# A change to a kernel

A Trainium2 kernel in raw Bass. Each change is traced through the code before it is run; then its result is given, and at the end why.

## The inputs

From the reference program:

~~~python
kernel_name = 'mk_gps_d1_gnn_r32_877eb1'
~~~

The reference program's inputs, by name, type and shape:

~~~text
x: float32 [625, 768]
src: int32 [10625]
dst: int32 [10625]
L0_gnn_W1s: float32 [768, 768]
L0_gnn_b1s: float32 [768]
L0_gnn_W1d: float32 [768, 768]
L0_gnn_b1d: float32 [768]
L0_gnn_attn1: float32 [8, 96]
L0_gnn_ln1_w: float32 [768]
L0_gnn_ln1_b: float32 [768]
L0_gnn_Wos: float32 [768, 768]
L0_gnn_bos: float32 [768]
L0_gnn_Wod: float32 [768, 768]
L0_gnn_bod: float32 [768]
L0_gnn_attno: float32 [1, 768]
L0_gnn_lno_w: float32 [768]
L0_gnn_lno_b: float32 [768]
L0_mix_qkv_w: float32 [2304, 768]
L0_mix_qkv_b: float32 [2304]
L0_mix_proj_w: float32 [768, 768]
L0_mix_proj_b: float32 [768]
L0_mix_proj_mat: float32 [256, 64]
L0_ffn_gate_weight: float32 [8, 768]
L0_ffn_gate_bias: float32 [8]
L0_ffn_w1: float32 [8, 512, 768]
L0_ffn_w2: float32 [8, 768, 512]
L0_ffn_w3: float32 [8, 512, 768]
L0_ffn_sw1: float32 [512, 768]
L0_ffn_sw2: float32 [768, 512]
L0_ffn_sw3: float32 [512, 768]
~~~

## The kernel

This version passes the check below. Parts that the changes do not touch are left out, as marked.

~~~python
from contextlib import ExitStack
import concourse.bass as bass
from concourse import mybir
ACT = mybir.ActivationFunctionType
ALU = mybir.AluOpType
AX = mybir.AxisListType
F32 = mybir.dt.float32
F32R = mybir.dt.float32r
F16 = mybir.dt.float16
I32 = mybir.dt.int32
N = 625
P = 125
T = N // P
D = 768
KC = D // 128
HALF = D // 2
TP = 626
# ... lines 18 to 21 left out
HEADS1 = 8
DX = D + HEADS1
MH = 12
MD = 64
MF = 256
EXPERTS = 9
INTER = 512
# ... lines 29 to 32 left out
PIECE = 1536
def build(nc, x, src, dst, W1s, b1s, W1d, b1d, attn1, ln1_w, ln1_b, Wos, bos, Wod, bod, attno, lno_w,
          lno_b, qkv_wT, qk_bcols, v_brow, proj_wT, proj_b, proj_matT, gate_wT, gate_bias, moe_w, out):
    ctx = ExitStack()
    with ctx:
        def sem(name):
            return ctx.enter_context(nc.semaphore(name))
        def sb(name, shape, dt, stack=ctx):
            return stack.enter_context(nc.sbuf_tensor(name, shape, dt))
        def zone(tensors):
            with ExitStack() as here:
                return [sb(name, shape, dt, here) for name, shape, dt in tensors]
        def dram(name, shape):
            return nc.dram_tensor(name, shape, F32, kind="Internal").ap()
        WL = [DX, D + 1]
        table_src = [dram(f"table_src{l}", (N, WL[l])) for l in range(2)]
        table_dst = [dram(f"table_dst{l}", (N, WL[l])) for l in range(2)]
        HL = [HEADS1, 1]
        dense_logits = [dram(f"dense_logits{l}", (N * N, HL[l])) for l in range(2)]
        ident = sb("ident", [128, 128], F32)
# ... lines 53 to 63 left out
        stats = sb("stats", [P, T, 2, 6], F32)
        mv = sb("mv", [P, T, 2], F32)
        std = sb("std", [P, T], F32)
        rstd = sb("rstd", [P, T], F32)
        eps_ln = sb("eps_ln", [128, 1], F32)
# ... lines 69 to 71 left out
        mix_rden = sb("mix_rden", [P, T, MH], F32)
# ... lines 73 to 84 left out
        counts, rows = zone([("counts", [P, T, N], F32), ("rows", [P, 4, D], F32)])
        (hid,) = zone([("hid", [128, 2, IC, TP], F32R)])
        sb("zone_d", [128, T * N + 4 * D], F32)
        fs = sb("fs", [P, T, DX], F32)
        (wraw8,) = zone([("wraw8", [128, KC, HALF], F32)])
        xt = sb("xt", [128, T * D], F32)
        xt_v = xt[:, 0:KC * N].rearrange("p (k n) -> p k n", k=KC)
        x2 = xt[0:P, :].rearrange("p (t d) -> p t d", t=T)
        (at,) = zone([("at", [128, 2, KC, TP], F32R)])
        mix_qt, mix_kt, mix_v, mix_kp, mix_kv = zone([
# ... lines 95 to 101 stand in the diff
            ("wraw0", [128, KC, HALF], F32), ("wraw1", [128, KC, HALF], F32), ("fd_stage", [P, T, DX], F32)])
# ... lines 103 to 111 stand in the diff
            ("wp8", [128, 2, KC, HALF], F32R), ("wp9", [128, 2, KC, HALF], F32R)])
        wp, wraw = [wp0, wp1] * 4 + [wp8, wp9], [wraw0, wraw1] * 4 + [wraw8, wraw9]
        _, neg, elu_o_t, elu_m_t = zone([
            ("under_neg", [P, 6 * KC * HALF + T * DX], F32), ("neg", [P, N], F32),
            ("elu_o", [P, D], F32), ("elu_m", [P, D], F32)])
        dl2, dpt2, elu_o2, elu_m2 = zone([
            ("dl2", [P, T, N], F32), ("dpt2", [P, 4 * N], F32), ("elu_o2", [P, D], F32), ("elu_m2", [P, D], F32)])
        _, gnn, _, xf = zone([
            ("under_gnn", [P, 2 * G * DX], F32), ("gnn", [P, T, D], F32),
            ("under_xf", [P, 6 * 6 * INTER - 2 * G * DX - 2 * T * D], F32), ("xf", [P, T, D], F32)])
        (we,) = zone([("we", [128, 6, 6 * INTER], F32R)])
        _, eraw, silu = zone([("under_we", [128, 6 * 6 * INTER], F32), ("eraw", [128, 3, PIECE], F32),
                              ("silu", [128, 2, TP], F32)])
# ... lines 125 to 136 stand in the diff
        tables_written = sem("tables_written")
        pool_turn = sem("pool_turn")
        neg_ready, filled = sem("neg_ready"), sem("filled")
        gathered = [[sem(f"gathered{l}_{j}") for j in range(G)] for l in range(2)]
        ext_ready, z_ready, relu_ready = sem("ext_ready"), sem("z_ready"), sem("relu_ready")
# ... lines 142 to 145 left out
        dl_loaded = [[sem(f"dl_loaded{l}_{i}") for i in range((2, T)[l])] for l in range(2)]
# ... lines 147 to 149 left out
        pt_full = [sem(f"pt_full{l}") for l in range(2)]
        pt_copied = [sem(f"pt_copied{l}") for l in range(2)]
# ... lines 152 to 155 left out
        out_ready = [sem(f"out_ready{l}") for l in range(2)]
        mixc_loaded = sem("mixc_loaded")
        mixw_loaded = [sem(f"mixw_loaded{i}") for i in range(2)]
        mix_full, mix_used = sem("mix_full"), sem("mix_used")
# ... lines 160 to 166 stand in the diff
        e_hi, e_lo = sem("e_hi"), sem("e_lo")
        up_full, silu_done, hid_f, hid_hi, hid_lo = (sem(n) for n in
            ("up_full", "silu_done", "hid_f", "hid_hi", "hid_lo"))
        down_full, down_used = sem("down_full"), sem("down_used")
        out_stored = sem("out_stored")
        step = sem("step")
# ... lines 173 to 184 stand in the diff
        PT_SLOTS = 4
        AGG_LAG, COPY_LAG, NORM_LAG, ELU_LAG, OUT_LAG = 2, (3, 0), (4, 2), (5, 2), (6, 2)
        def row(v):
# ... lines 188 to 194 stand in the diff
                sp.dma_start(rows[:, slot, :], row(v)).then_inc(rows_loaded[name], 16)
            def load_half(q):
# ... lines 197 to 199 left out
                sp.dma_start(wraw[q][:, :, :], w.rearrange("(k p) n -> p k n", p=128)
                             [:, :, h * HALF:(h + 1) * HALF]).then_inc(raw_loaded[q % 2], 16)
# ... lines 202 to 207 left out
            sp.dma_start(gate_b[:, :], gate_bias.rearrange("(a d) -> a d", a=1).to_broadcast([P, 8])).then_inc(small_loaded, 16)
            sp.dma_start(gate_w_raw[:, :, :], gate_wT.rearrange("(k p) n -> p k n", p=128)).then_inc(small_loaded, 16)
            def fill(l, cs):
                for c in cs:
                    sp.dma_start(cell_rows[l][c].rearrange("p (h s) -> p h s", s=N),
                                 neg[:, :].unsqueeze(1).to_broadcast([P, HL[l], N])).then_inc(filled, 16)
            load_half(2)
            sp.wait_ge(neg_ready, 1)
            fill(0, (0,))
            load_half(3)
# ... lines 218 to 229 stand in the diff
                if l == 0:
                    sp.wait_ge(hot_used, ET)
                for c in range(T):
# ... lines 233 to 235 left out
                    if c >= 2:
                        sp.wait_ge(exp_ready[l], (c - 1) * HL[l])
                    sp.dma_start(dl1[c % 2][:, :], cell_rows[l][c]).then_inc(dl_loaded[l][c % 2], 16)
            store_tables(0)
            load_rows(0, ln1_w, 'ln1')
# ... lines 241 to 263 stand in the diff
                    sp.dma_start(mix_w[:, r % 2, :, s * 128:(s + 1) * 128], qkv_pairs[r][:, :, s, :]).then_inc(mixw_loaded[r % 2], 16)
# ... lines 265 to 271 stand in the diff
                sp.dma_start(eraw[:, q % 3, :], moe_w[bass.ds(e, 1) if not isinstance(e, int) else slice(e, e + 1), q, :, :]
                             .rearrange("a p n -> (a p) n")).then_inc(eraw_loaded[q % 3], 16)
# ... lines 274 to 283 left out
            sp.dma_start(out.rearrange("(t p) d -> p t d", p=P), x2).then_inc(out_stored, 16)
            sp.wait_ge(out_stored, 16)
        @block.gpsimd
        def _(pool):
            pool.memset(ident[:, :], 0.0).then_inc(const_ready, 1)
            pool.wait_ge(const_ready, 1)
            pool.affine_select(out=ident[:, :], in_=ident[:, :], compare_op=ALU.not_equal, fill=1.0, base=0,
                               pattern=[[-1, 128]], channel_multiplier=1).then_inc(const_ready, 1)
            pool.iota(iota_i[:, :], pattern=[[1, TP]], base=0, channel_multiplier=0).then_inc(const_ready, 1)
# ... lines 293 to 299 stand in the diff
                    pool.indirect_dma_start(
                        out=ring_s[:, j, 0:WL[l]], out_offset=None, in_=table_src[l],
# ... lines 302 to 305 left out
                def scatter(j):
                    pool.indirect_dma_start(
                        out=dense_logits[l], out_offset=bass.IndirectOffsetOnAxis(ap=idx_cur[:, j, 2:3], axis=0),
                        in_=logits[:, j, 0:HL[l]], in_offset=None).then_inc(scattered[l], 16)
# ... lines 310 to 329 left out
            pool.wait_ge(prep_done, 2)
            edges(1)
        @block.scalar
        def _(act):
            ticks = [0]
            def after(ins):
# ... lines 336 to 351 stand in the diff
                    if q >= 2:
# ... lines 353 to 361 stand in the diff
                one = slice(t, t + 1) if first else bass.ds(t, 1)
                if not first:
                    act.wait_ge(hot_used, t - G + 1)
                act.activation(hot_d[:, j, :], iota_h[0:P, :], ACT.Square, scale=0.25,
                               bias=dst_bias[:, one]).then_inc(hot_square, 1)
                act.wait_ge(hot_square, t + 1)
                act.activation(hot_d[:, j, :], hot_d[:, j, :], ACT.Relu, scale=-16.0, bias=1.0).then_inc(hot_d_ready, 1)
                act.wait_ge(z_ready, t + 1)
                act.activation(ring_s[:, j, 0:D], ring_s[:, j, 0:D], ACT.Relu, scale=0.8).then_inc(relu_ready, 1)
# ... lines 371 to 376 left out
            for c in range(T):
                act.copy(counts[:, c, 0:512], ps[0:P, c, :])
# ... lines 379 to 390 stand in the diff
                        act.wait_ge(max_ready[l], c + 1)
                    if l == 0:
                        if c >= 2:
                            act.wait_ge(pt_full[l], u - 2 * H + 1)
                        o, i = dl1[2 + c % 2][:, h, :], dl1[c % 2][:, :].rearrange("p (s h) -> p h s", h=H)[:, h, :]
                    else:
                        o = i = dl2[:, c, :]
                    act.activation(o, i, ACT.Exp, bias=mxv[:, c, h:h + 1]).then_inc(exp_ready[l], 1)
# ... lines 399 to 405 stand in the diff
                    if 0 <= v < H * T:
                        act.wait_ge(pt_full[l], v + 1)
# ... lines 408 to 410 left out
                        act.copy(pt[:, m * N:(m + 1) * N], pt_psum(v)).then_inc(pt_copied[l], 1)
                    c, rest = divmod(u - ELU_LAG[l] + 1, H)
                    if rest == 0 and 1 <= c <= T:
                        elu_m = (elu_m_t, elu_m2)[l][:, :]
# ... lines 415 to 437 stand in the diff
                    last = act.activation(dstt[:, m, c0:c1], ps[:, b, 0:c1 - c0], ACT.Identity,
                                          bias=qk_bias[:, which * KC + r:which * KC + r + 1])
                elif kind == "v":
# ... lines 441 to 446 left out
                elif kind == "qp":
                    c0, c1 = MIX_COLS[i % 2]
                    last = features(mix_qp[:, h, i // 2, c0:c1], ps[:, b, 0:c1 - c0])
                elif kind == "kv":
                    last = act.copy(mix_kv[:, h, :, :], ps[:, b, 0:2 * (MD + 1)].rearrange("p (m d) -> p m d", m=2))
# ... lines 452 to 465 stand in the diff
            def split_hi(e, qs):
                for q in qs:
                    act.wait_ge(eraw_loaded[q % 3], 32 * e + 16 * (q // 3 + 1))
                    m, h = q // 2, q % 2
                    act.copy(we[:, 2 * m, h * PIECE:(h + 1) * PIECE], eraw[:, q % 3, :]).then_inc(e_hi, 1)
            def expert(e, first):
# ... lines 472 to 477 left out
                for j in range(IC):
# ... lines 479 to 483 left out
                    act.activation(silu[:, j % 2, 314:TP], ps[:, a + 1, 0:312], ACT.Silu).then_inc(silu_done, 1)
                    act.wait_ge(hid_f, IC * e + j + 1)
                    act.copy(hid[:, 0, j, :], silu[:, j % 2, :]).then_inc(hid_hi, 1)
# ... lines 487 to 490 left out
        def _(dve):
            ticks = [0]
            def after(ins):
# ... lines 494 to 534 stand in the diff
                    dve.tensor_tensor(wp[q][:, 1, :, :], wraw[q][:, :, :], wp[q][:, 0, :, :].bitcast(F32),
                                      ALU.subtract).then_inc(w_lo, 1)
            def products_out(q, dest, bias_row, name, attention=False, tiles=range(T)):
                h = q % 2
                dve.wait_ge(rows_loaded[name], 48 if name == "gat1" else 32 if name == "gat2" else 16)
                for t in tiles:
                    u = 5 * q + t
                    dve.wait_ge(mm_full, u + 1)
                    dve.tensor_tensor(dest[:, t, h * HALF:(h + 1) * HALF], ps[0:P, u % 4, 0:HALF],
                                      rows[:, bias_row, h * HALF:(h + 1) * HALF], ALU.add).then_inc(mm_used, 1)
                    if attention:
                        dve.wait_ge(mm_used, u + 1)
# ... lines 547 to 557 left out
            dve.wait_ge(idx_loaded, 32)
            dve.wait_ge(const_ready, 3)
# ... lines 560 to 566 left out
            after(dve.memset(cw[:, :, 8:9], 1.0))
            after(dve.scalar_tensor_tensor(out=idx_all[:, :, 2], in0=dst_f[:, :], scalar=float(N), in1=src_f[:, :],
# ... lines 569 to 578 stand in the diff
            weights_lo([3])
            products_out(2, fd_stage, 1, "gat1", attention=True)
            products_out(3, fd_stage, 1, "gat1", attention=True)
            def edges_first():
                DH = D // HEADS1
                dve.wait_ge(prep_done, 1)
# ... lines 585 to 612 left out
            def edges_second():
# ... lines 614 to 616 left out
                def tile(i, j, first, base):
# ... lines 618 to 626 left out
                    dve.scalar_tensor_tensor(out=ring_d[:, j, 0:D], in0=ring_s[:, j, 0:D], scalar=0.0, in1=rows[:, 2, :],
                                             op0=ALU.max, op1=ALU.mult, accum_out=relu_dot[:, j:j + 1]).then_inc(step, 1)
                    dve.wait_ge(step, n + 2)
                    dve.tensor_tensor(logits[:, j, 0:1], relu_dot[:, j:j + 1], ring_s[:, j, D:D + 1], ALU.add).then_inc(edge_done[1], 1)
# ... lines 631 to 636 left out
                def divide():
                    dve.wait_ge(mix_used, len(MIX_STEPS))
# ... lines 639 to 647 stand in the diff
                    if n == DIV_AT:
                        divide()
# ... lines 650 to 656 stand in the diff
                for u in range(3 * G - DIV_AT - TR_AT - 2, 2 * T):
# ... lines 658 to 674 stand in the diff
                elu_o, elu_m = (elu_o_t[:, :], elu_m_t[:, :]) if l == 0 else (elu_o2[:, :], elu_m2[:, :])
                def maxima(c, h0, h1):
# ... lines 677 to 680 left out
                def negate(c):
                    dve.tensor_scalar(mxv[:, c, 0:H], mxv[:, c, 0:H], -1.0, None, ALU.mult).then_inc(max_ready[l], 1)
# ... lines 683 to 690 left out
                if l == 1:
                    for c in range(1, T):
                        after(maxima(c, 0, 1))
# ... lines 694 to 700 stand in the diff
                        if c + 1 < T and 1 <= h <= 4:
# ... lines 702 to 705 left out
                    if l == 1 and u == 0:
                        dve.memset(at[:, :, :, N:TP].bitcast(F32), 0.0)
                        dve.wait_ge(xagain_loaded, 16)
                        dve.wait_ge(mm_used, 50)
# ... lines 710 to 713 left out
                    c, rest = divmod(u - NORM_LAG[l] + 1, H)
# ... lines 715 to 737 left out
                    c, rest = divmod(u - OUT_LAG[l] + 1, H)
                    if rest == 0 and 1 <= c <= T:
# ... lines 740 to 742 left out
                        if l == 0:
                            last = dve.scalar_tensor_tensor(out=dest[:, c, :], in0=elu_m, scalar=-1.0, in1=elu_o,
                                                            op0=ALU.add, op1=ALU.add)
# ... lines 746 to 777 stand in the diff
            weights_lo([7])
            products_out(6, fd_stage, 1, "gat2", attention=True)
            products_out(7, fd_stage, 1, "gat2", attention=True)
            dve.memset(mix_v[:, :, :, :, MD:MD + 1], 1.0).then_inc(prep_done, 1)
            edges_second()
            dve.wait_ge(rows_loaded["ln2"], 32)
# ... lines 784 to 791 stand in the diff
                    m, h = q // 2, q % 2
                    part = slice(h * PIECE, (h + 1) * PIECE)
                    dve.tensor_tensor(we[:, 2 * m + 1, part], eraw[:, q % 3, :], we[:, 2 * m, part].bitcast(F32),
                                      ALU.subtract).then_inc(e_lo, 1)
# ... lines 796 to 852 left out
        def _(pe):
            def mm3(o, lt, r, start, stop):
# ... lines 855 to 873 stand in the diff
                    for k in range(KC):
                        last = mm3(ps[0:P, u % 4, 0:HALF],
                                   lambda s: at[:, s, k, t * P:(t + 1) * P],
# ... lines 877 to 887 stand in the diff
            pe.wait_ge(hot_d_ready, 1)
            cbanks = [(c, 0, 0, 512) for c in range(T)] + [(5 if c < 4 else 6, c * 113 if c < 4 else 0, 512, N) for c in range(T)]
# ... lines 890 to 900 left out
            with pe.Fori(1, NG) as i:
                for j in range(G):
# ... lines 903 to 921 stand in the diff
                        pe.wait_ge(probs_ready[l], u + 1)
                        if u >= 2:
                            pe.wait_ge(pt_copied[l], u - 1)
# ... lines 925 to 927 left out
                        last.then_inc(pt_full[l], 1)
                    v = u - AGG_LAG
                    if v >= 0:
                        c, h = divmod(v, H)
                        m = v % PT_SLOTS
                        pe.wait_ge(pt_copied[l], v + 1)
                        if h == 0 and c >= 2:
                            pe.wait_ge(elu_min[l], c - 1)
                        for part in range(1 if H > 1 else 2):
                            w = DH if H > 1 else HALF
                            col = h * DH + part * HALF
                            o = ps[0:P, 4 + 2 * (c % 2) + col // HALF, col % HALF:col % HALF + w]
                            for s in range(T):
                                last = pe.matmul(o, pt[:, m * N + s * P:m * N + (s + 1) * P], fs[:, s, col:col + w],
# ... lines 942 to 956 stand in the diff
            def emptied(kind, r, h):
                pe.wait_ge(mix_used, mix_count(kind, r, h))
            for n, (kind, r, h, i) in enumerate(MIX_STEPS):
# ... lines 960 to 995 left out
                else:
                    emptied("qp", r, h)
                    emptied("kv", r, h)
                    for t in range(T):
                        for f in range(2):
# ... lines 1001 to 1025 stand in the diff
            w2v = [we[:, 4 + s, :].rearrange("p (k d) -> p k d", d=D) for s in range(2)]
            def expert(e, first):
# ... lines 1028 to 1069 left out
MIX_STEPS = mixer_steps()
# ... lines 1071 to 1073 left out
def mix_bank(n):
    kind, _, h, _ = MIX_STEPS[n]
# ... lines 1076 to 1122 left out
~~~

## The check

Each version is built for the chip and then run in the instruction-level simulator with its race detector on. The run must end, and the outputs must be finite and agree with the reference within bounds. A version can fail by a data race, a semaphore race, a deadlock, NaN or inf, wrong values, a read of memory that it has not written, or a refusal by the build. The simulator fills memory that was never written with NaN and refuses most reads of bytes that still belong to an earlier tile.

## Change 1, to the kernel above

~~~diff
--- before.py
+++ after.py
@@ -95,7 +95,7 @@
             ("mix_qt", [128, 2, N], F32), ("mix_kt", [128, 2, N], F32), ("mix_v", [P, 2, T, 2, MD + 1], F32),
             ("mix_kp", [P, 2, T, MF], F32), ("mix_kv", [128, 2, 2, MD + 1], F32)])
         dl1 = zone([("dl_a", [P, N * 8], F32), ("dl_b", [P, N * 8], F32), ("de_a", [P, 8, N], F32),
-                    ("de_b", [P, 8, N], F32), ("dpt", [P, 40 * P], F32)])
+                    ("de_b", [P, 8, N], F32), ("under_raw", [P, 2 * KC * TP - 5000 + 1], F32), ("dpt", [P, 4 * N], F32)])
         sb("zone_a", [128, 2 * KC * TP], F32)
         wp0, wp1, wraw0, wraw1, fd_stage = zone([
             ("wp0", [128, 2, KC, HALF], F32R), ("wp1", [128, 2, KC, HALF], F32R),
@@ -103,9 +103,9 @@
         ring_s, ring_d, hot_s, hot_d = zone([
             ("ring_s", [P, G, DX], F32), ("ring_d", [P, G, DX], F32),
             ("hot_s", [P, G, TP], F16), ("hot_d", [P, G, TP], F16)])
-        _, mix_w, mix_out, pmt, v_row, mix_qp = zone([
+        _, mix_w, pmt, v_row, mix_out, mix_qp = zone([
             ("under_ring", [P, 2 * G * DX], F32), ("mix_w", [128, 2, KC, 3 * 128], F32),
-            ("mix_out", [P, T, MH, MD + 1], F32), ("pmt", [128, MF], F32), ("v_row", [1, D], F32),
+            ("pmt", [128, MF], F32), ("v_row", [1, D], F32), ("mix_out", [P, T, MH, MD + 1], F32),
             ("mix_qp", [128, 2, 2, N], F32)])
         _, wraw9, wp8, wp9 = zone([
             ("under_ring2", [P, 2 * G * DX], F32), ("wraw9", [128, KC, HALF], F32),
@@ -125,12 +125,13 @@
         sb("zone_c", [128, 6 * 6 * INTER + 3 * PIECE + 2 * TP - T * D], F32)
         b1 = sb("b1", [P, T, D], F32)
         ps = ctx.enter_context(nc.psum_tensor("ps", [128, 8, 512], F32))
-        x_loaded, idx_loaded, const_ready, prep_done = (sem(n) for n in
-            ("x_loaded", "idx_loaded", "const_ready", "prep_done"))
+        x_loaded = [sem(f"x_loaded{t}") for t in range(T)]
+        idx_loaded, const_ready, prep_done = (sem(n) for n in
+            ("idx_loaded", "const_ready", "prep_done"))
         small_loaded = sem("small_loaded")
         rows_loaded = {name: sem("rows_" + name) for name in ("gat1", "ln1", "attn2", "gat2", "ln2", "proj")}
         ln_var, ln_std, ln_done = sem("ln_var"), sem("ln_std"), sem("ln_done")
-        tr_full, tr_hi, tr_lo, xt_copied = sem("tr_full"), sem("tr_hi"), sem("tr_lo"), sem("xt_copied")
+        tr_full, tr_hi, tr_lo = sem("tr_full"), sem("tr_hi"), sem("tr_lo")
         raw_loaded = [sem(f"raw_loaded{i}") for i in range(2)]
         w_hi, w_lo = sem("w_hi"), sem("w_lo")
         mm_full, mm_used = sem("mm_full"), sem("mm_used")
@@ -160,7 +161,6 @@
         mixr_done = sem("mixr_done")
         mixo_done = sem("mixo_done")
         xagain_loaded, xagain_used = sem("xagain_loaded"), sem("xagain_used")
-        xf_ready, xf_full, xf_hi, xf_lo = sem("xf_ready"), sem("xf_full"), sem("xf_hi"), sem("xf_lo")
         gate_full, gate_exp, gate_done = sem("gate_full"), sem("gate_exp"), sem("gate_done")
         gw_hi, gw_lo = sem("gw_hi"), sem("gw_lo")
         eraw_loaded = [sem(f"eraw_loaded{i}") for i in range(3)]
@@ -173,12 +173,14 @@
         astep = sem("astep")
         def pt_psum(u):
             return ps[0:P, 2 * (u % 2):2 * (u % 2) + 2, :].rearrange("p a b -> p (a b)")[:, 512 - 4 * P:512 + P]
-        def xf_psum(c):
-            return (ps[:, 2 * (c % 2):2 * (c % 2) + 2, :].rearrange("p a b -> p (a b)")[:, 512 - 4 * P:512 + 2 * P]
+        def tr_psum(n, t):
+            b = (0 if n in (1, 3) else 4) + 2 * (t % 2)
+            return (ps[:, b:b + 2, :].rearrange("p a b -> p (a b)")[:, 512 - 4 * P:512 + 2 * P]
                     .rearrange("p (k n) -> p k n", k=KC))
+        def ln_count(n, t):
+            return n * T + t + 1 if n < 2 else 2 * T + 2 * t + (n - 2) + 1
         block = ctx.enter_context(nc.Block())
-        TR = KC
-        MM = 10
+        TABLES = 16 * 2 * T
         cell_rows = [dense_logits[l].rearrange("(t p s) h -> t p (s h)", t=T, p=P) for l in range(2)]
         weights = [W1s, W1d, Wos, Wod, proj_wT]
         half_of = [(w, h) for w in weights for h in range(2)]
@@ -188,7 +190,8 @@
             return v.rearrange("(a d) -> a d", a=1).to_broadcast([P, D])
         @block.sync
         def _(sp):
-            sp.dma_start(b1[:, :, :], x.rearrange("(t p) d -> p t d", p=P)).then_inc(x_loaded, 16)
+            for t in range(T):
+                sp.dma_start(b1[:, t, :], x[t * P:(t + 1) * P, :]).then_inc(x_loaded[t], 16)
             sp.dma_start(src_i[:, :], src.rearrange("(p t) -> p t", p=P)).then_inc(idx_loaded, 16)
             sp.dma_start(dst_i[:, :], dst.rearrange("(p t) -> p t", p=P)).then_inc(idx_loaded, 16)
             def load_rows(slot, v, name):
@@ -218,12 +221,11 @@
             fill(0, range(1, T))
             fill(1, range(T))
             def store_tables(l):
-                sp.wait_ge(mm_used, 20 * l + 10)
-                sp.wait_ge(ext_ready, 2 * T * l + T)
-                sp.dma_start(table_src[l].rearrange("(t p) d -> p t d", p=P), fs[:, :, 0:WL[l]]).then_inc(tables_written, 16)
-                sp.wait_ge(mm_used, 20 * l + 20)
-                sp.wait_ge(ext_ready, 2 * T * l + 2 * T)
-                sp.dma_start(table_dst[l].rearrange("(t p) d -> p t d", p=P), fd_stage[:, :, 0:WL[l]]).then_inc(tables_written, 16)
+                for n, (table, rows_of) in enumerate(((table_src[l], fs), (table_dst[l], fd_stage))):
+                    for t in range(T):
+                        sp.wait_ge(mm_used, 20 * l + 10 * n + 5 + t + 1)
+                        sp.wait_ge(ext_ready, (2 * l + n) * T + t + 1)
+                        sp.dma_start(table[t * P:(t + 1) * P, :], rows_of[:, t, 0:WL[l]]).then_inc(tables_written, 16)
             def load_logits(l):
                 sp.wait_ge(scattered[l], 16 * ET)
                 sp.wait_ge(edge_done[l], ET)
@@ -241,23 +243,25 @@
             load_rows(1, ln1_b, 'ln1')
             load_logits(0)
             load_rows(2, attno, 'attn2')
-            sp.wait_ge(ln_done, 2)
-            load_rows(0, bos, 'gat2')
-            load_rows(1, bod, 'gat2')
+            def load_gat2():
+                sp.wait_ge(ln_done, 2 * T)
+                load_rows(0, bos, 'gat2')
+                load_rows(1, bod, 'gat2')
+            sp.wait_ge(pt_full[0], 4 * HEADS1)
             for q in range(4, 8):
-                if q == 4:
-                    sp.wait_ge(out_ready[0], T)
                 load_half(q)
+                if q == 5:
+                    load_gat2()
             store_tables(1)
-            load_rows(0, lno_w, 'ln2')
-            load_rows(1, lno_b, 'ln2')
-            load_rows(3, proj_b, 'proj')
-            sp.wait_ge(tables_written, 64)
             sp.dma_start(pmt[0:MD, :], proj_matT).then_inc(mixc_loaded, 16)
             sp.dma_start(pmt[MD:128, :], proj_matT).then_inc(mixc_loaded, 16)
             sp.dma_start(v_row[:, :], v_brow).then_inc(mixc_loaded, 16)
             qkv_pairs = qkv_wT.rearrange("(k p) (s r m) -> r p k s m", p=128, s=3, m=128)
             for r in range(KC):
+                if r == 2:
+                    load_rows(0, lno_w, 'ln2')
+                    load_rows(1, lno_b, 'ln2')
+                    load_rows(3, proj_b, 'proj')
                 if r >= 2:
                     sp.wait_ge(mix_full, mix_count("v", r - 2, 0))
                 for s in range(3):
@@ -265,7 +269,7 @@
             sp.wait_ge(mix_full, mix_count("v", KC - 1, 0))
             load_half(8)
             load_half(9)
-            sp.wait_ge(tr_full, 3 * TR)
+            sp.wait_ge(tr_full, 3 * T)
             sp.dma_start(b1[:, :, :], x.rearrange("(t p) d -> p t d", p=P)).then_inc(xagain_loaded, 16)
             load_logits(1)
             def load_piece(e, q):
@@ -293,7 +297,7 @@
             pool.memset(eps_ln[:, :], LN_EPS).then_inc(const_ready, 1)
             pool.memset(neg[:, :], NEG).then_inc(neg_ready, 1)
             def edges(l):
-                pool.wait_ge(tables_written, 32 * (l + 1))
+                pool.wait_ge(tables_written, TABLES * (l + 1))
                 pool.wait_ge(prep_done, 1)
                 pool.wait_ge(filled, 160)
                 def gather(j):
@@ -336,16 +340,15 @@
                 ticks[0] += 1
                 ins.then_inc(astep, 1)
                 act.wait_ge(astep, ticks[0])
-            def ln_sqrt(n, ts=slice(0, T)):
-                act.wait_ge(ln_var, n + 1)
-                act.activation(std[:, ts], mv[:, ts, 1], ACT.Sqrt, bias=eps_ln[0:P, :]).then_inc(ln_std, 1)
-            def transposed_hi(n, keep=False):
-                for k in range(KC):
-                    u = n * TR + k
-                    a = 4 + 2 * (u % 2)
-                    act.wait_ge(tr_full, u + 1)
-                    act.copy(at[:, 0, k, 0:4 * P], ps[:, a, 0:4 * P])
-                    act.copy(at[:, 0, k, 4 * P:N], ps[:, a + 1, 0:P]).then_inc(tr_hi, 1)
+            def ln_sqrt(n, t):
+                act.wait_ge(ln_var, ln_count(n, t))
+                act.activation(std[:, t:t + 1], mv[:, t, 1:2], ACT.Sqrt, bias=eps_ln[0:P, :]).then_inc(ln_std, 1)
+            def transposed_hi(n, t):
+                cols = slice(t * P, (t + 1) * P)
+                act.wait_ge(tr_full, n * T + t + 1)
+                if n == 0:
+                    act.copy(xt_v[:, :, cols], tr_psum(n, t))
+                act.copy(at[:, 0, :, cols], tr_psum(n, t)).then_inc(tr_hi, 1)
             def weights_hi(qs):
                 for q in qs:
                     act.wait_ge(raw_loaded[q % 2], 16 * (q // 2 + 1))
@@ -353,9 +356,14 @@
                         act.wait_ge(mm_full, 5 * (q - 1))
                     act.copy(wp[q][:, 0, :, :], wraw[q][:, :, :]).then_inc(w_hi, 1)
             act.wait_ge(const_ready, 4)
-            ln_sqrt(0)
-            weights_hi([0, 1])
-            transposed_hi(0)
+            for t in range(T + 2):
+                if t < T:
+                    ln_sqrt(0, t)
+                if t == T:
+                    weights_hi([0])
+                if t >= 2:
+                    transposed_hi(0, t - 2)
+            weights_hi([1])
             weights_hi([2, 3])
             act.wait_ge(prep_done, 1)
             def relu(t, j, first=False):
@@ -379,12 +387,9 @@
                 b, o = (5, c * 113) if c < 4 else (6, 0)
                 last = act.copy(counts[:, c, 512:N], ps[0:P, b, o:o + 113])
             last.then_inc(counts_ready, 1)
-            def xf_transposed_hi(c):
-                act.wait_ge(xf_full, c + 1)
-                act.copy(at[:, 0, :, c * P:(c + 1) * P], xf_psum(c)).then_inc(xf_hi, 1)
             def dense(l):
                 H = HL[l]
-                pt = dl1[4] if l == 0 else dpt2
+                pt = dl1[5] if l == 0 else dpt2
                 def exps(u):
                     c, h = divmod(u, H)
                     if h == 0:
@@ -399,7 +404,7 @@
                 if l == 1:
                     for u in range(T):
                         exps(u)
-                for u in range(H * T + OUT_LAG[l]):
+                for u in range(H * T + OUT_LAG[l] + (2 if l == 0 else 0)):
                     if l == 0 and u < H * T:
                         exps(u)
                     v = u - COPY_LAG[l]
@@ -415,23 +420,30 @@
                         act.wait_ge(elu_min[l], c)
                         act.activation(elu_m, elu_m, ACT.Exp).then_inc(elu_exp[l], 1)
                         if l == 1:
-                            ln_sqrt(2 + 2 * (c - 1), slice(c - 1, c))
+                            ln_sqrt(2, c - 1)
                             if c >= 3:
-                                xf_transposed_hi(c - 3)
-                            ln_sqrt(3 + 2 * (c - 1), slice(c - 1, c))
+                                transposed_hi(3, c - 3)
+                            ln_sqrt(3, c - 1)
+                        elif c == T:
+                            transposed_hi(1, 0)
+                            transposed_hi(1, 1)
+                    c, rest = divmod(u - OUT_LAG[l], H)
+                    if l == 0 and rest == 0 and 1 <= c <= T:
+                        ln_sqrt(1, c - 1)
             dense(0)
-            ln_sqrt(1)
-            weights_hi([4, 5])
-            transposed_hi(1)
-            weights_hi([6, 7])
+            weights_hi([4])
+            for t in range(2, T):
+                transposed_hi(1, t)
+            weights_hi([5, 6, 7])
             act.wait_ge(edge_done[1], 1)
-            act.wait_ge(tables_written, 64)
             def features(o, src):
                 after(act.activation(o, src, ACT.Relu, scale=1.0 / 16))
                 return act.activation(o, o, ACT.Copy, bias=1e-3)
             for n, (kind, r, h, i) in enumerate(MIX_STEPS):
                 act.wait_ge(mix_full, n + 1)
                 b, m = mix_bank(n), r % 2
+                if (kind, r, h, i) == ("qp", 0, 0, 0):
+                    act.wait_ge(tables_written, 2 * TABLES)
                 if kind in ("q", "k"):
                     which, dstt = (0, mix_qt) if kind == "q" else (1, mix_kt)
                     c0, c1 = MIX_COLS[i]
@@ -452,14 +464,14 @@
                 else:
                     last = act.copy(mix_out[:, :, 2 * r + h, :], ps[0:P, b, 0:T * (MD + 1)].rearrange("p (t d) -> p t d", t=T))
                 last.then_inc(mix_used, 1)
-            act.wait_ge(mixo_done, 1)
+            for t in range(T):
+                transposed_hi(2, t)
             weights_hi([8, 9])
-            transposed_hi(2)
             act.wait_ge(small_loaded, 48)
             act.copy(gate_w_hi[:, :, :], gate_w_raw[:, :, :]).then_inc(gw_hi, 1)
             dense(1)
-            xf_transposed_hi(3)
-            xf_transposed_hi(4)
+            transposed_hi(3, 3)
+            transposed_hi(3, 4)
             act.wait_ge(gate_full, 1)
             act.activation(gate_s[:, :, :], ps[0:P, 7, 0:T * 8].rearrange("p (t e) -> p t e", t=T), ACT.Exp,
                            scale=-1.0).then_inc(gate_exp, 1)
@@ -494,41 +506,25 @@
                 ticks[0] += 1
                 ins.then_inc(step, 1)
                 dve.wait_ge(step, ticks[0])
-            def layer_norm(n, srct, dstt, wb=False):
-                for t in range(T):
-                    for h in range(2):
-                        last = dve.bn_stats(stats[:, t, h, :], srct[:, t, h * HALF:(h + 1) * HALF])
+            def ln_stats(t, src):
+                for h in range(2):
+                    last = dve.bn_stats(stats[:, t, h, :], src[:, h * HALF:(h + 1) * HALF])
                 after(last)
-                for t in range(T):
-                    last = dve.bn_aggr(mv[:, t, :], stats[:, t, :, :].rearrange("p a b -> p (a b)"))
-                last.then_inc(ln_var, 1)
-                dve.wait_ge(ln_std, n + 1)
-                after(dve.reciprocal(rstd[:, :], std[:, :]))
-                if wb:
-                    for s, op0, op1 in ((0, ALU.subtract, ALU.mult), (1, ALU.mult, ALU.add)):
-                        for t in range(T):
-                            last = dve.scalar_tensor_tensor(
-                                out=dstt[:, t, :], in0=(srct, dstt)[s][:, t, :],
-                                scalar=(mv[:, t, 0:1], rstd[:, t:t + 1])[s], in1=rows[:, s, :], op0=op0, op1=op1)
-                        if s == 0:
-                            after(last)
-                else:
-                    for t in range(T):
-                        last = dve.tensor_scalar(dstt[:, t, :], srct[:, t, :], mv[:, t, 0:1], rstd[:, t:t + 1],
-                                                 ALU.subtract, ALU.mult)
-                last.then_inc(ln_done, 1)
-                dve.wait_ge(ln_done, n + 1)
-            def transposed_lo(n):
-                for k in range(KC):
-                    u = n * TR + k
-                    a = 4 + 2 * (u % 2)
-                    dve.wait_ge(tr_hi, u + 1)
-                    if n == 0:
-                        dve.tensor_copy(xt_v[:, k, 0:4 * P], ps[:, a, 0:4 * P])
-                        dve.tensor_copy(xt_v[:, k, 4 * P:N], ps[:, a + 1, 0:P])
-                    dve.tensor_tensor(at[:, 1, k, 0:4 * P], ps[:, a, 0:4 * P], at[:, 0, k, 0:4 * P].bitcast(F32), ALU.subtract)
-                    dve.tensor_tensor(at[:, 1, k, 4 * P:N], ps[:, a + 1, 0:P], at[:, 0, k, 4 * P:N].bitcast(F32),
-                                      ALU.subtract).then_inc(tr_lo, 1)
+                dve.bn_aggr(mv[:, t, :], stats[:, t, :, :].rearrange("p a b -> p (a b)")).then_inc(ln_var, 1)
+            def ln_rstd(n, t):
+                dve.wait_ge(ln_std, ln_count(n, t))
+                after(dve.reciprocal(rstd[:, t:t + 1], std[:, t:t + 1]))
+            def normalise(t, src, dst):
+                return dve.tensor_scalar(dst, src, mv[:, t, 0:1], rstd[:, t:t + 1], ALU.subtract, ALU.mult)
+            def normalise_rows(t, v):
+                after(dve.scalar_tensor_tensor(out=v, in0=v, scalar=mv[:, t, 0:1], in1=rows[:, 0, :],
+                                               op0=ALU.subtract, op1=ALU.mult))
+                return dve.scalar_tensor_tensor(out=v, in0=v, scalar=rstd[:, t:t + 1], in1=rows[:, 1, :],
+                                                op0=ALU.mult, op1=ALU.add)
+            def transposed_lo(n, t):
+                cols = slice(t * P, (t + 1) * P)
+                dve.wait_ge(tr_hi, n * T + t + 1)
+                dve.tensor_tensor(at[:, 1, :, cols], tr_psum(n, t), at[:, 0, :, cols].bitcast(F32), ALU.subtract).then_inc(tr_lo, 1)
             def weights_lo(qs):
                 for q in qs:
                     dve.wait_ge(w_hi, q + 1)
@@ -569,10 +565,18 @@
                                            op0=ALU.mult, op1=ALU.add))
             dve.tensor_scalar(dst_bias[:, :], dst_f[:, :], -0.25, None, ALU.mult)
             first_indices()
-            dve.wait_ge(x_loaded, 16)
-            layer_norm(0, b1, b1)
-            weights_lo([0, 1])
-            transposed_lo(0)
+            for t in range(T + 2):
+                if t < T:
+                    dve.wait_ge(x_loaded[t], 16)
+                    ln_stats(t, b1[:, t, :])
+                if 1 <= t <= T:
+                    ln_rstd(0, t - 1)
+                    normalise(t - 1, b1[:, t - 1, :], b1[:, t - 1, :]).then_inc(ln_done, 1)
+                if t == T:
+                    weights_lo([0])
+                if t >= 2:
+                    transposed_lo(0, t - 2)
+            weights_lo([1])
             products_out(0, fs, 0, "gat1", attention=True)
             weights_lo([2])
             products_out(1, fs, 0, "gat1", attention=True)
@@ -639,9 +643,8 @@
                     dve.reciprocal(mix_rden[:, :, :], mix_out[:, :, :, MD]).then_inc(mixr_done, 1)
                     dve.wait_ge(mixr_done, 1)
                     for t in range(T):
-                        last = dve.tensor_tensor(b1[:, t, :].rearrange("p (h d) -> p h d", d=MD), mix_out[:, t, :, 0:MD],
-                                                 mix_rden[:, t, :].unsqueeze(2).to_broadcast([P, MH, MD]), ALU.mult)
-                    last.then_inc(mixo_done, 1)
+                        dve.tensor_tensor(b1[:, t, :].rearrange("p (h d) -> p h d", d=MD), mix_out[:, t, :, 0:MD],
+                                          mix_rden[:, t, :].unsqueeze(2).to_broadcast([P, MH, MD]), ALU.mult).then_inc(mixo_done, 1)
                 DIV_AT, TR_AT = 2, 4
                 for n in range(3 * G):
                     tile(NG - 3 + n // G, n % G, False, base)
@@ -650,7 +653,8 @@
                     if n in (DIV_AT + 2, DIV_AT + 3):
                         weights_lo([8 + n - DIV_AT - 2])
                     if n == DIV_AT + TR_AT:
-                        transposed_lo(2)
+                        for t in range(T):
+                            transposed_lo(2, t)
                     if n > DIV_AT + TR_AT + 1:
                         u = n - DIV_AT - TR_AT - 2
                         products_out(8 + u // T, x2, 3, "proj", tiles=(u % T,))
@@ -658,17 +662,6 @@
                     products_out(8 + u // T, x2, 3, "proj", tiles=(u % T,))
                 ticks[0] = base + 2 * ET
             edges_first()
-            def chunk_norm(n, c, src):
-                for h in range(2):
-                    last = dve.bn_stats(stats[:, c, h, :], src[:, h * HALF:(h + 1) * HALF])
-                after(last)
-                dve.bn_aggr(mv[:, c, :], stats[:, c, :, :].rearrange("p a b -> p (a b)")).then_inc(ln_var, 1)
-                dve.wait_ge(ln_std, n + 1)
-                after(dve.reciprocal(rstd[:, c:c + 1], std[:, c:c + 1]))
-            def xf_transposed_lo(c):
-                dve.wait_ge(xf_hi, c + 1)
-                cols = slice(c * P, (c + 1) * P)
-                dve.tensor_tensor(at[:, 1, :, cols], xf_psum(c), at[:, 0, :, cols].bitcast(F32), ALU.subtract).then_inc(xf_lo, 1)
             def dense(l, dest):
                 H = HL[l]
                 DH = D // H
@@ -694,7 +687,7 @@
                         negate(c)
                     for u in range(T):
                         probs(u)
-                for u in range(H * T + OUT_LAG[l]):
+                for u in range(H * T + OUT_LAG[l] + (2 if l == 0 else 0)):
                     if l == 0 and u < H * T:
                         c, h = divmod(u, H)
                         probs(u)
@@ -746,32 +739,39 @@
                         else:
                             last = dve.tensor_tensor(dest[:, c, :], elu_m, elu_o, ALU.add)
                         last.then_inc(out_ready[l], 1)
+                        dve.wait_ge(out_ready[l], c + 1)
                         if l == 1:
                             finish(c)
-                dve.wait_ge(out_ready[l], T)
+                        else:
+                            ln_stats(c, b1[:, c, :])
+                    if l == 0 and u in (H * T + 4, H * T + 6):
+                        transposed_lo(1, (u - H * T - 4) // 2)
+                    c, rest = divmod(u - OUT_LAG[l] - 1, H)
+                    if l == 0 and rest == 0 and 1 <= c <= T:
+                        if c == 1:
+                            dve.wait_ge(rows_loaded["ln1"], 32)
+                        ln_rstd(1, c - 1)
+                        normalise_rows(c - 1, b1[:, c - 1, :]).then_inc(ln_done, 1)
             def finish(c):
-                dve.wait_ge(out_ready[1], c + 1)
                 o = gnn[:, c, :]
-                chunk_norm(2 + 2 * c, c, o)
-                after(dve.scalar_tensor_tensor(out=o, in0=o, scalar=mv[:, c, 0:1], in1=rows[:, 0, :],
-                                               op0=ALU.subtract, op1=ALU.mult))
-                after(dve.scalar_tensor_tensor(out=o, in0=o, scalar=rstd[:, c:c + 1], in1=rows[:, 1, :],
-                                               op0=ALU.mult, op1=ALU.add))
+                ln_stats(c, o)
+                ln_rstd(2, c)
+                after(normalise_rows(c, o))
                 after(dve.tensor_tensor(x2[:, c, :], x2[:, c, :], o, ALU.add))
                 if c >= 2:
-                    xf_transposed_lo(c - 2)
-                chunk_norm(3 + 2 * c, c, x2[:, c, :])
-                dve.tensor_scalar(xf[:, c, :], x2[:, c, :], mv[:, c, 0:1], rstd[:, c:c + 1],
-                                  ALU.subtract, ALU.mult).then_inc(xf_ready, 1)
+                    transposed_lo(3, c - 2)
+                ln_stats(c, x2[:, c, :])
+                ln_rstd(3, c)
+                normalise(c, x2[:, c, :], xf[:, c, :]).then_inc(ln_done, 1)
             dve.wait_ge(counts_ready, 1)
             dve.wait_ge(scattered[0], 16 * ET)
             first_indices()
             dense(0, b1)
-            dve.wait_ge(rows_loaded["ln1"], 32)
-            layer_norm(1, b1, b1, wb=True)
-            weights_lo([4, 5])
+            weights_lo([4])
+            for t in range(2, T):
+                transposed_lo(1, t)
+            weights_lo([5])
             dve.wait_ge(rows_loaded["attn2"], 16)
-            transposed_lo(1)
             products_out(4, fs, 0, "gat2", attention=True)
             weights_lo([6])
             products_out(5, fs, 0, "gat2", attention=True)
@@ -784,8 +784,8 @@
             dve.wait_ge(gw_hi, 1)
             dve.tensor_tensor(gate_w_lo[:, :, :], gate_w_raw[:, :, :], gate_w_hi[:, :, :].bitcast(F32), ALU.subtract).then_inc(gw_lo, 1)
             dense(1, gnn)
-            xf_transposed_lo(3)
-            xf_transposed_lo(4)
+            transposed_lo(3, 3)
+            transposed_lo(3, 4)
             def split_lo(e, qs):
                 for q in qs:
                     dve.wait_ge(e_hi, 6 * e + q + 1)
@@ -855,19 +855,22 @@
                 pe.matmul(o, lt(0), r(0), start=start, stop=False)
                 pe.matmul(o, lt(0), r(1), start=False, stop=False)
                 return pe.matmul(o, lt(1), r(0), start=False, stop=stop)
-            def transposes(n, srct):
+            def transposes(n, t, src):
+                if n == 2:
+                    pe.wait_ge(mixo_done, t + 1)
+                else:
+                    pe.wait_ge(ln_done, (n - (n == 3)) * T + t + 1)
+                if t >= 2:
+                    pe.wait_ge(tr_lo, n * T + t - 1)
+                elif n in (1, 3):
+                    pe.wait_ge(pt_copied[n // 2], HL[n // 2] * T)
                 for k in range(KC):
-                    u = n * TR + k
-                    a = 4 + 2 * (u % 2)
-                    if u >= 2:
-                        pe.wait_ge(tr_lo, u - 1)
-                    for t in range(T):
-                        o = ps[:, a, t * P:(t + 1) * P] if t < 4 else ps[:, a + 1, 0:P]
-                        last = pe.transpose(o, srct[:, t, k * 128:(k + 1) * 128], ident[0:P, 0:P])
-                    last.then_inc(tr_full, 1)
-            def products(q):
+                    last = pe.transpose(tr_psum(n, t)[:, k, :], src[:, t, k * 128:(k + 1) * 128], ident[0:P, 0:P])
+                last.then_inc(tr_full, 1)
+            def products(q, n):
                 pe.wait_ge(w_lo, q + 1)
                 for t in range(T):
+                    pe.wait_ge(tr_lo, n * T + t + 1)
                     u = 5 * q + t
                     if u >= 4:
                         pe.wait_ge(mm_used, u - 3)
@@ -877,11 +880,10 @@
                                    lambda s: wp[q][:, s, k, :], k == 0, k == KC - 1)
                     last.then_inc(mm_full, 1)
             pe.wait_ge(const_ready, 2)
-            pe.wait_ge(ln_done, 1)
-            transposes(0, b1)
-            pe.wait_ge(tr_lo, TR)
+            for t in range(T):
+                transposes(0, t, b1)
             for q in range(4):
-                products(q)
+                products(q, 0)
             pe.wait_ge(mm_used, 20)
             pe.wait_ge(prep_done, 1)
             pe.wait_ge(hot_ready, 1)
@@ -903,19 +905,10 @@
                     pe.wait_ge(hot_ready, G * i + j + 1)
                     pe.wait_ge(hot_d_ready, G * i + j + 1)
                     count(j, False)
-            def xf_transposes(c):
-                pe.wait_ge(xf_ready, c + 1)
-                if c >= 2:
-                    pe.wait_ge(xf_lo, c - 1)
-                else:
-                    pe.wait_ge(pt_copied[1], T)
-                for k in range(KC):
-                    last = pe.transpose(xf_psum(c)[:, k, :], xf[:, c, k * 128:(k + 1) * 128], ident[0:P, 0:P])
-                last.then_inc(xf_full, 1)
             def dense(l):
                 H = HL[l]
                 DH = D // H
-                pt = dl1[4] if l == 0 else dpt2
+                pt = dl1[5] if l == 0 else dpt2
                 for u in range(H * T + AGG_LAG):
                     if u < H * T:
                         c, h = divmod(u, H)
@@ -942,15 +935,14 @@
                                                  start=s == 0, stop=s == T - 1)
                         last.then_inc(agg_full[l], 1)
                         if l == 1 and c >= 2:
-                            xf_transposes(c - 2)
+                            transposes(3, c - 2, xf)
             pe.wait_ge(counts_ready, 1)
             dense(0)
-            pe.wait_ge(out_ready[0], T)
-            pe.wait_ge(ln_done, 2)
-            transposes(1, b1)
-            pe.wait_ge(tr_lo, 2 * TR)
+            for t in range(T):
+                transposes(1, t, b1)
+            pe.wait_ge(tr_lo, 2 * T)
             for q in range(4, 8):
-                products(q)
+                products(q, 1)
             pe.wait_ge(mm_used, 40)
             pe.wait_ge(prep_done, 3)
             pe.wait_ge(mixc_loaded, 48)
@@ -1001,25 +993,24 @@
                             last = pe.matmul(ps[0:P, b, t * (MD + 1):(t + 1) * (MD + 1)], mix_qp[:, h, f, t * P:(t + 1) * P],
                                              mix_kv[:, h, f, :], start=f == 0, stop=f == 1)
                 last.then_inc(mix_full, 1)
-            pe.wait_ge(mixo_done, 1)
-            transposes(2, b1)
-            pe.wait_ge(tr_lo, 3 * TR)
+            for t in range(T):
+                transposes(2, t, b1)
             for q in (8, 9):
-                products(q)
+                products(q, 2)
             pe.wait_ge(mm_used, 50)
             dense(1)
             def gate_product(t):
-                pe.wait_ge(xf_lo, t + 1)
+                pe.wait_ge(tr_lo, 3 * T + t + 1)
                 for k in range(KC):
                     last = mm3(ps[0:P, 7, t * 8:(t + 1) * 8], lambda s: at[:, s, k, t * P:(t + 1) * P],
                                lambda s: (gate_w_hi, gate_w_lo)[s][:, k, :], k == 0, k == KC - 1)
                 return last
-            xf_transposes(3)
+            transposes(3, 3, xf)
             pe.wait_ge(gw_lo, 1)
             pe.wait_ge(elu_min[1], 4)
             for t in range(3):
                 gate_product(t)
-            xf_transposes(4)
+            transposes(3, 4, xf)
             gate_product(3)
             gate_product(4).then_inc(gate_full, 1)
             w13 = [[we[:, 2 * m + s, :].rearrange("p (k i) -> p k i", i=INTER) for s in range(2)] for m in range(2)]
~~~

### Trace

1. The hunks, in order:
   - dl1 zone: a spacer `under_raw` goes in, and `dpt` becomes 4*N wide as dl1[5].
   - Mixer zone: `pmt` and `v_row` move before `mix_out`.
   - Semaphores: `x_loaded` per tile; `xt_copied` and the `xf_*` set go.
   - `tr_psum(n, t)` takes banks 0-3 for n in (1, 3) and banks 4-7 otherwise. `ln_count` and `TABLES` = 160 are new.
   - SP: x and the tables move per tile. Weight halves 4-7 load after pt_full[0] ≥ 32. The wait on 64 tables goes.
   - Pool: waits on `TABLES`.
   - ACT: `ln_sqrt` and `transposed_hi` work per tile. In the tail, `weights_hi([8, 9])` moves after the n=2 transposes.
   - DVE: per-tile norms and `transposed_lo`; per-tile `mixo_done`.
   - PE: `transposes(n, t, src)`; `products(q, n)`.

2. dl1 overlay, in floats from the start of `at`. `at` is 0..7512, wp0 ..12120, wp1 ..16728, wraw0 ..19032, wraw1 ..21336, fd_stage ..25216. The dl1 parts are dl_a 0..5000, dl_b ..10000, de_a ..15000, de_b ..20000, spacer 2513, and dpt from 22520 to 25020. Does the early load of half 4 or 5 hit live data? wraw0 and wraw1 meet only de_b, used for c = 1 and 3. `sp.wait_ge(pt_full[0], 4 * HEADS1)` means the transposes of c = 3 have been done by PE. dpt lies above wraw1. The four slots of 625 fill exactly 2500. This closes.

3. Does writing `at` inside dense(0) hit dl_a or dl_b? ACT reaches `transposed_hi(1, 0)` at u = 44, after its own exps for u < 40. Those exps had waited on `max_ready` for each tile, so the DVE maxima are over as well. DVE writes its half only after `tr_hi`. This closes.

4. Layer norm 1 counts, H = 8, OUT_LAG 6. DVE statistics run at u = 8c+5 (last 45), the ACT square root at 8c+6 (last 46) and the DVE normalisation at 8c+7 (last 47); the loops run to 47. `ln_count(1, t)` gives 6..10. PE `transposes(1, 0)` waits for ln_done 6 and pt_copied[0] 40, and t = 1 needs ln_done 7. Neither needs `tr_lo`, so ACT passes u = 44. DVE at 44 and 46 does `transposed_lo` for t = 0 and 1. At t = 2 PE waits for tr_lo 6, which is the first of these. After the loop both ACT and DVE take weight 4, then t = 2..4, then weight 5: the same order on both sides. No cycle.

5. The n = 0 loop: ACT does `weights_hi([0])` at t = 5 before `transposed_hi(0, 3)`, and DVE does `weights_lo([0])` at t = 5 before `transposed_lo(0, 3)`. PE at t = 3 needs tr_lo 2, which DVE posts at its t = 3. The orders match. The banks are 4-7, apart from the products' banks 0-3. The Trainium skill's PSUM page names two engines on one bank and quadrant as the collision; `tr_hi` before each low-half read and `tr_lo` before each rewrite keep the three engines apart here.

6. Mixer overlay. The value of G is left out. mix_out and mix_qp may cover fd_stage while it is stored; ACT waits for `2 * TABLES` = 320 before the first qp output. The pmt and v_row loads follow `mm_used` 40, so wraw and wp readers are done. Whether mix_w and v_row stay below fd_stage depends on the unseen G.

7. The n = 2 stage on ACT, after the mixer steps, is:
   `for t in range(T): transposed_hi(2, t)` and then `weights_hi([8, 9])`.
   `transposed_hi(2, t)` waits for `tr_full` ≥ 10 + t + 1: 11, 12, 13, 14, 15. Weight pieces 0-7 have put w_hi at 8.

8. PE in the n = 2 stage: t = 0 waits for mixo_done 1, t = 1 for 2. For t = 2 the line `pe.wait_ge(tr_lo, n * T + t - 1)` asks for 11. After n = 0 and n = 1, tr_lo stands at 10. So PE posts tr_full 11 and 12 and then needs the low half of tile 0 of this stage.

9. DVE in `edges_second`: DIV_AT = 2, TR_AT = 4. At n = 2 `divide()` posts five mixo_done. At n = 4, `if n in (DIV_AT + 2, DIV_AT + 3): weights_lo([8 + n - DIV_AT - 2])` calls weights_lo([8]), whose first line is `dve.wait_ge(w_hi, q + 1)`, that is w_hi ≥ 9. `transposed_lo(2, t)` comes only at n = 6.

10. Can DVE pass n = 4? w_hi 9 comes only from ACT's `weights_hi([8, 9])`, which stands behind all five `transposed_hi(2, t)`. ACT passes t = 0 and 1, then waits for tr_full 13 at t = 2. That needs PE's t = 2, which waits for tr_lo 11. That increment comes from DVE's `transposed_lo(2, 0)` at n = 6, behind the wait at n = 4. DVE waits for ACT, ACT for PE, PE for DVE. The Trainium skill's PSUM page calls the ScalarE and VectorE queues strict FIFO, so neither engine can reach its later instruction. The old ACT order put `weights_hi([8, 9])` before `transposed_hi(2)`, and the same DVE order met it.

11. Could another line release it? `tr_lo` is incremented only in `transposed_lo`, and the printed code raises `w_hi` only in `weights_hi`. SP does not help: in the printed lines its load of halves 8 and 9 waits only on the mixer, but a loaded raw buffer does not move ACT past tile 2. More bufs of PSUM are not in play, since tiles 0 and 2 share banks 4-5.

12. Remaining places: `tr_full` ≥ 15 before b1 is reloaded is correct in count but never reached. The n = 3 counts (ln_done 10 + t + 1, tr_lo 15 + t - 1) agree with their posts. Of the faults, the three-way wait of step 10 is independent of timing; the overlay question on G stays only possible. The forecast is a hang in the second layer's edge phase, with DVE waiting for w_hi 9, ACT for tr_full 13 and PE for tr_lo 11.

Verdict before the run: it deadlocks (chance of passing: 3 in 100).

### Result

The version deadlocked.

~~~text
DeadlockException: Deadlock detected!
simulate(): machine quiescent with 21 timeline(s) still parked — deadlock:
  core 0 I-1563: parked on SemWait { wait: SyncWait { sync_type: semaphore, id: 118, ant_name: Some("tr_full"), wait_mode: sem_ge_imm, wait_value: Some(13), wait_reg: None }, receive_overhead_ns: 8 }
  core 0 I-202: parked on SemWait { wait: SyncWait { sync_type: semaphore, id: 118, ant_name: Some("tr_full"), wait_mode: sem_ge_imm, wait_value: Some(15), wait_reg: None }, receive_overhead_ns: 0 }
  core 0 I-2755: parked on SemWait { wait: SyncWait { sync_type: semaphore, id: 123, ant_name: Some("w_hi"), wait_mode: sem_ge_imm, wait_value: Some(9), wait_reg: None }, receive_overhead_ns: 7 }
  core 0 I-5957: parked on SemWait { wait: SyncWait { sync_type: semaphore, id: 120, ant_name: Some("tr_lo"), wait_mode: sem_ge_imm, wait_value: Some(11), wait_reg: None }, receive_overhead_ns: 29 }
[cut]
~~~

## Trying a fix

Step 10 found this cycle: the parked `w_hi` 9, `tr_full` 13 and `tr_lo` 11 are its DVE, ACT and PE waits; `tr_full` 15 matches SP's. The message is cut. DVE must defer weights 8 and 9 past its transposes, keeping ACT's new order, which protects `mix_out` under `wp8`.

~~~diff
--- before.py
+++ after.py
@@ -651,6 +651,6 @@
                     if n == DIV_AT:
                         divide()
-                    if n in (DIV_AT + 2, DIV_AT + 3):
-                        weights_lo([8 + n - DIV_AT - 2])
+                    if n == DIV_AT + TR_AT + 1:
+                        weights_lo([8, 9])
                     if n == DIV_AT + TR_AT:
                         for t in range(T):
~~~

At n = 6 DVE posts `tr_lo` 11 to 15, so PE and ACT finish five tiles; ACT then raises `w_hi` to 9 and 10, which DVE meets at n = 7, before `products_out` begins at n = 8. ACT writes `wp8` only after `tr_full` 15, hence after five `mixo_done`. The semaphore totals stay the same. The remaining risk is the overlay of `mix_w` and `v_row` with `fd_stage`, which rests on the unseen G, and later stages the hang hid. Chance of passing: 86 in 100.

The patched version passed the check.

The pass confirms that the cycle is gone; the patched version was not run on a chip. The patch cures the fault and keeps ACT's new order. It gives up the spread of the two low-half splits over n = 4 and 5. "DVE must defer" is too strong: ACT could split weights 8 and 9 before its tile loop, after `act.wait_ge(mixo_done, T)`. The pass proves no hunk alone.

## Why change 1 failed

The deciding rule is that an engine meets its waits in program order; it comes from the skill's strict FIFO for ScalarE and VectorE and from the code's waits. Before the change ACT ran `weights_hi([8, 9])` ahead of `transposed_hi(2)`, matching DVE's order, and `act.wait_ge(mixo_done, 1)` stood before both. A chip would hang too: the debugging page lists unsatisfiable semaphore waits as a cause (not run).

The trace in hindsight. Steps 7 to 10 decided it, and their values recur in the message. Step 11's "waits only on the mixer" cannot be read off in full, since lines of `load_half` are left out, but SP parked at its later wait stands past both loads. Step 6 rested on the left-out G and left the place of `mix_w` and `v_row` open; the patched version's pass, with that layout unchanged, shows no fault there in the simulator. The trace did not set down that the change also dropped ACT's explicit `mixo_done` wait. In the patched version ACT's wait for the last tile's transposes, which follow all five `mixo_done` posts, still stands before the copies into `wp8` and `wp9`.

To carry over. When a change moves a producer (here `weights_hi`) past waits of a handshake with a limited number of tiles in flight, list each engine's waits in program order and check that they close no cycle. The producer must not stand behind a wait that needs a post which its consumer makes only after waiting for that producer. The two engines need not use the same order: a producer that stands earlier than its consumer needs it adds no such cycle, if its own waits can be met there.
